# A change to a kernel

A Trainium2 kernel in raw Bass. Each change is traced through the code before it is run; then its result is given, and at the end why.

## The inputs

From the reference program:

~~~python
kernel_name = 'mk_flamingo_gated_d1_seqx_r8_a998d9'
~~~

The reference program's inputs, by name, type and shape:

~~~text
x: float32 [4, 256, 256]
ctx_1024: float32 [4, 256, 128]
g_xattn: float32 [1]
g_ffn: float32 [1]
L0_xattn_in_proj_w: float32 [256, 128]
L0_xattn_conv_w: float32 [256, 4]
L0_xattn_conv_b: float32 [256]
L0_xattn_x_proj_w: float32 [40, 256]
L0_xattn_dt_proj_w: float32 [256, 8]
L0_xattn_dt_proj_b: float32 [256]
L0_xattn_A_log: float32 [256, 16]
L0_xattn_D: float32 [256]
L0_ffn_gate_w: float32 [256, 8]
L0_ffn_w0: float32 [8, 256, 512]
L0_ffn_w1: float32 [8, 256, 512]
L0_ffn_wo: float32 [8, 512, 256]
L0_ffn_decoder_segment_ids: int32 [4, 256]
L0_ffn_decoder_positions: int32 [4, 256]
~~~

## The kernel

This version passes the check below. Parts that the changes do not touch are left out, as marked.

~~~python
from contextlib import ExitStack
import numpy as np
import concourse.bass as bass
from concourse import mybir
F32 = mybir.dt.float32
F32R = mybir.dt.float32r
I32 = mybir.dt.int32
U32 = mybir.dt.uint32
ALU = mybir.AluOpType
ACT = mybir.ActivationFunctionType
AX_X = mybir.AxisListType.X
P = 128
B, L, DX = 4, 256, 256
DM, DI, DS, DC, DR = 128, 256, 16, 4, 8
E, MH, TOPK = 8, 512, 2
TOK = B * L
NBLK = TOK // P
NQ = 2
# ... lines 19 to 21 left out
NT = NQ * DS * 2
SLOTS = (TOK * TOPK - E) // P + E
# ... lines 24 to 28 left out
ADD_NEXT_AT = 59
ROUTER_AT, LOGITS_AT, STATS_AT = 57, 60, (56, 57, 59)
RAW_AT, LOW_AT, ROOT_AT = 4, 3, 62
UNROLL = 6
WARM = 1
# ... lines 34 to 42 stand in the diff
RING = 4
C_RING = 4
def build(nc, x, ctx_1024, g_xattn, g_ffn, in_proj_w, conv_w, conv_b, x_proj_w, dt_proj_w, dt_proj_b,
          A_log, D, gate_w, w0, w1, wo, out):
    stack = ExitStack()
    with stack:
        def sb(name, shape, dt=F32):
            return stack.enter_context(nc.sbuf_tensor(name, shape, dt))
        def sem(name):
# ... lines 52 to 62 left out
        ctx_sb = early_part(NBLK * DM).rearrange("p (t d) -> p t d", t=NBLK)
# ... lines 64 to 80 left out
        zs = in_WO(2).rearrange("p e k n -> p (e k n)").rearrange("p (t d) -> p t d", t=NBLK)
        C_rep = in_WO(3).rearrange("p e k n -> p (e k n)").rearrange("p (r t) -> p r t", r=C_RING)
# ... lines 83 to 91 left out
        xn = u[:, :, :, :].rearrange("p q h t -> p (q h t)").rearrange("p (t d) -> p t d", t=NBLK)
        at_xs = nc.sbuf_base
        xs = sb("xs", [P, NBLK, DX])
        x_cols = xs[:, :, :].rearrange("p t (d k) -> p t k d", k=2)
        z_cols = zs.rearrange("p t (l r) -> p t r l", r=2)
        ident = sb("ident", [P, P])
        ones = sb("ones", [P, P])
        scaled_id = sb("scaled_id", [P, P])
        mean_mat = sb("mean_mat", [P, P])
        before = sb("before", [P, P])
# ... lines 102 to 110 left out
        stats = sb("stats", [P, 2, NBLK, 6])
        mv = sb("mv", [P, 2, NBLK, 2])
        vare = sb("vare", [P, 2, NBLK])
        std = sb("std", [P, 2, NBLK])
        rstd = sb("rstd", [P, 2, NBLK])
# ... lines 116 to 120 left out
        ended = lg[:, 0:SLOTS * E].rearrange("p (s e) -> p s e", e=E)
        gc, gc_gz = sb("gc", [P, 2, E]), sb("gc_gz", [P, 2, E])
        base = sb("base", [P, NBLK, E])
        logits = sb("logits", [P, NBLK, E])
        top = sb("top", [P, NBLK, 8])
        topi = sb("topi", [P, NBLK, 8], U32)
# ... lines 127 to 129 left out
        spare_id = sb("spare_id", [P, 1])
        hot = sb("hot", [P, NQ, TOPK, QBLK, E])
        mask = sb("mask", [P, E, NBLK])
        rank = sb("rank", [P, NBLK, E])
        carry = sb("carry", [P, E, NBLK])
        upto = sb("upto", [P, E, NBLK])
        iota_k = sb("iota_k", [P, E, NBLK])
        over = sb("over", [P, E, NBLK])
        tiles = sb("tiles", [P, E])
        tile_end = sb("tile_end", [P, E])
        first_slot = sb("first_slot", [P, E])
        iota_s = sb("iota_s", [P, SLOTS, E])
        iota_c = sb("iota_c", [P, 1, COLS])
        slot_f = sb("slot_f", [P, SLOTS])
        slot_tab = sb("slot_tab", [P, SLOTS], I32)
# ... lines 145 to 151 left out
        spare = sb("spare", [P, COLS])
        y_at = sb("y_at", [P, COLS], U32)
        x_at = sb("x_at", [P, COLS], U32)
        gap = sb("gap", [P, NBLK])
        egap = sb("egap", [P, NBLK])
        eden = sb("eden", [P, NBLK])
        wts = sb("wts", [P, NQ, TOPK, QBLK])
        w_at = sb("w_at", [P, COLS])
# ... lines 160 to 166 left out
        slot_w = overlay("slot_w", [P, 2, NQ * TOPK * QBLK, COLS], at_dA)
        w_hi, w_lo = (overlay(name, [P, NQ * TOPK * QBLK], at_dA + (6 + i) * 512) for i, name in enumerate(("w_hi", "w_lo")))
        slot_id = overlay("slot_id", [P, NQ * TOPK * QBLK, COLS], at_hC + 2 * DX * 4)
# ... lines 170 to 175 left out
        W0_hi, W1_hi = overlay("W0_hi", [P, E, 2, MH], at_W0_hi), overlay("W1_hi", [P, E, 2, MH], at_W1_hi)
# ... lines 177 to 179 left out
        PD = [stack.enter_context(nc.psum_tensor(f"PD{i}", [P, 512], F32)) for i in range(2)]
        PU = [stack.enter_context(nc.psum_tensor(f"PU{i}", [P, 512], F32)) for i in range(2)]
        PY = stack.enter_context(nc.psum_tensor("PY", [P, 2, QT], F32))
        PZ = [stack.enter_context(nc.psum_tensor(f"PZ{i}", [P, 512], F32)) for i in range(2)]
        bank = [PD[0][:, :], PD[1][:, :], PU[0][:, :], PU[1][:, :], PY[:, 0, :], PY[:, 1, :], PZ[0][:, :], PZ[1][:, :]]
        xprojT_ps = [bank[3][:, h * 64:h * 64 + DR + 2 * DS] for h in range(2)]
        dtwT_ps = [bank[3][0:DR, (h + 1) * P:(h + 2) * P] for h in range(2)]
        gc_ps = bank[3][:, 3 * P:3 * P + 2 * E]
        dt_w_ps = bank[6]
        inwT_ps = bank[0][:, 0:2 * P]
        XI = {(0, 0): bank[0], (1, 0): bank[2], (1, 1): bank[5]}
        CONV = bank[1]
        DRAW = [bank[i] for i in (6, 7, 6, 7)]
# ... lines 193 to 200 stand in the diff
        tapw_ok, ctxT_ps, ctxT_ok, ctxT_act, tapT_ps, tapT_ok = map(sem, ("tapw_ok", "ctxT_ps", "ctxT_ok", "ctxT_act", "tapT_ps", "tapT_ok"))
        smallT_ps, small_ok, Aexp_ok, Aneg_ok, sel_ok = map(sem, ("smallT_ps", "small_ok", "Aexp_ok", "Aneg_ok", "sel_ok"))
        tanh_ok, stats_ok, ln_var, rstd_ok, nmr_ok, zs_ok = map(sem, ("tanh_ok", "stats_ok", "ln_var", "rstd_ok", "nmr_ok", "zs_ok"))
        inwT_ps_ok, inwT_ok, xi_ps = map(sem, ("inwT_ps_ok", "inwT_ok", "xi_ps"))
        taps_ok = {(q, h): sem(f"taps_ok{q}{h}") for q, h in ((0, 0), (1, 0), (1, 1))}
        conv_ps, u_ok, xd_ps, dt_ok, bc_hi, bc_lo, draw_ps, abs_ok, relu_ok, sp_exp_ok, sp_ln_ok, one_plus, rest_ok = map(
            sem, ("conv_ps", "u_ok", "xd_ps", "dt_ok", "bc_hi", "bc_lo", "draw_ps", "abs_ok", "relu_ok", "sp_exp_ok", "sp_ln_ok",
                  "one_plus", "rest_ok"))
        delta_ok, du_ok = sem("delta_ok"), sem("du_ok")
        delta_ps, delta_copied, du_pool = map(sem, ("delta_ps", "delta_copied", "du_pool"))
        dec_clear, b_ps, c_ps, c_ok = sem("dec_clear"), sem("b_ps"), sem("c_ps"), sem("c_ok")
        diag_ok, gz_ok, x2_ps, logits_ok = sem("diag_ok"), sem("gz_ok"), sem("x2_ps"), sem("logits_ok")
        exp_done, dbu_done, scan_done, hc_done, y_done = map(sem, ("exp_done", "dbu_done", "scan_done", "hc_done", "y_done"))
        row_f_ok = sem("row_f_ok")
        x_stored, row_hot_ok, slot_id_ok, table_ps, y_at_ok, x_at_ok = map(
            sem, ("x_stored", "row_hot_ok", "slot_id_ok", "table_ps", "y_at_ok", "x_at_ok"))
        x2_ok, stats2_ok, ln_var2, rstd2_ok, nmr2_ok, xn_ok, logit_ps = map(
            sem, ("x2_ok", "stats2_ok", "ln_var2", "rstd2_ok", "nmr2_ok", "xn_ok", "logit_ps"))
        gc_ok, xT_turned, xT_kept, base_ps, base_kept = map(
            sem, ("gc_ok", "xT_turned", "xT_kept", "base_ps", "base_kept"))
# ... lines 221 to 227 stand in the diff
        dtwT_ok, dt_w_made, dt_w_ok, first_tap, base_ok = map(sem, ("dtwT_ok", "dt_w_made", "dt_w_ok", "first_tap", "base_ok"))
        relu_act, tap_act, gate_ps, gc_gz_ok, gz_id_ok = map(sem, ("relu_act", "tap_act", "gate_ps", "gc_gz_ok", "gz_id_ok"))
        x_in = [sem("x_in0"), sem("x_in1")]
        xT_ps, xT_ok, g_ps, u_ps, silu_ok, hid_ok, hidT_ps, hidT_ok, hidT_split, WO_ok, WO_split, y_ps, y_sb = map(
            sem, ("xT_ps", "xT_ok", "g_ps", "u_ps", "silu_ok", "hid_ok", "hidT_ps", "hidT_ok", "hidT_split", "WO_ok", "WO_split",
                  "y_ps", "y_sb"))
        y_out = [sem("y_out0"), sem("y_out1")]
        slot_hot_ok, wts_ok, slot_w_ok, w_at_ps, w_at_ok = map(sem, ("slot_hot_ok", "wts_ok", "slot_w_ok", "w_at_ps", "w_at_ok"))
        stored = sem("stored")
        block = stack.enter_context(nc.Block())
        u_made = (1, 3, 2, 4)
        def whole_part(i):
            w, e, k = SPLITS[i]
            return (W0, W1)[w][:, e, k, :]
        def hi_part(i):
            w, e, k = SPLITS[i]
            return (W0_hi, W1_hi)[w][:, e, k, :]
        def lo_part(i):
            w, e, k = SPLITS[i]
            return (W0_lo, W1_lo)[w][:, e, k, :]
        @block.sync
        def _(sp):
# ... lines 250 to 256 left out
            for i, gv in enumerate((g_xattn, g_ffn)):
                sp.dma_start(gates[:, i:i + 1], gv.rearrange("(a n) -> a n", a=1).to_broadcast((P, 1))).then_inc(ld["gates"], 16)
# ... lines 259 to 278 left out
            sp.wait_ge(hc_done, NT - 1)
            sp.wait_ge(exp_done, NT)
            sp.wait_ge(dbu_done, NT)
            load_WO(0)
            load_WO(1)
            sp.wait_ge(last_hc, 1)
# ... lines 285 to 290 left out
            for i in range(2):
                sp.wait_ge(y_out[i], 16 * ((SLOTS + 1 - i) // 2))
        @block.gpsimd
        def _(pool):
            pool.memset(ident[:, :], 0.0).then_inc(consts, 1)
            pool.wait_ge(consts, 1)
            pool.affine_select(out=ident[:, :], in_=ident[:, :], compare_op=ALU.not_equal, fill=1.0, base=0,
# ... lines 298 to 300 left out
            pool.tensor_tensor(sel[:, :], ident[:, BC_HI:BC_HI + 2 * DS], ident[:, BC_LO:BC_LO + 2 * DS], ALU.add).then_inc(sel_ok, 1)
            pool.memset(ones[:, :], 1.0).then_inc(consts, 1)
# ... lines 303 to 326 left out
            for h in range(2):
                pool.tensor_scalar(diag_D[:, h, :], ident[:, :], cols[:, 2, h:h + 1], None, ALU.mult).then_inc(diag_ok, 1)
            pool.wait_ge(tanh_ok, 1)
            pool.tensor_scalar(scaled_id[:, :], ident[:, :], tg[:, 0:1], None, ALU.mult).then_inc(gz_id_ok, 1)
            pool.wait_ge(gc_ok, 1)
            pool.tensor_scalar(gc_gz[:, :, :], gc[:, :, :], tg[:, 0:1], None, ALU.mult).then_inc(gc_gz_ok, 1)
            pool.wait_ge(Aexp_ok, 1)
            pool.tensor_scalar(Aneg[:, :, :], Aneg[:, :, :], -1.0, None, ALU.mult).then_inc(Aneg_ok, 1)
            def drive_input(c):
                pool.wait_ge(delta_copied, c)
                pool.wait_ge(u_ok, 2 * NQ)
                pool.tensor_tensor(du[c], delta[c], u[:, c // 2, c % 2, :], ALU.mult).then_inc(du_pool, 1)
# ... lines 339 to 341 left out
            def times_C(at, end):
                for n in range(at, end):
                    pair = n // 2
                    pool.wait_ge(c_ok, pair + 1)
# ... lines 346 to 348 left out
                    pool.tensor_tensor(hC[:, n % 2, :], states[:, n % RING, :], C_rep[:, pair % C_RING, :], ALU.mult).then_inc(hc_done, 1)
# ... lines 350 to 362 left out
            pool.wait_ge(x_at_ok, 1)
            def x_gather(s):
                if s >= 2:
                    pool.wait_ge(xT_ps, s - 1)
                pool.indirect_dma_start(out=x_tile[s % 2], out_offset=None, in_=x_rows,
                                        in_offset=bass.IndirectOffsetOnAxis(ap=x_at[:, s:s + 1], axis=0)).then_inc(x_in[s % 2], 16)
# ... lines 369 to 371 left out
            for s in range(SLOTS):
# ... lines 373 to 377 left out
                pool.indirect_dma_start(out=out, out_offset=bass.IndirectOffsetOnAxis(ap=y_at[:, s:s + 1], axis=0),
                                        in_=y_tile[s % 2], in_offset=None, compute_op=ALU.add).then_inc(y_out[s % 2], 16)
        @block.scalar
        def _(act):
# ... lines 382 to 388 left out
            act.activation(inwT, inwT_ps, ACT.Copy).then_inc(inwT_ok, 1)
            act.wait_ge(ctxT_ps, 2 * QB * NQ)
            act.wait_ge(ctxT_ok, 1)
            act.activation(ctxT[:, QB:, DC - 1:].rearrange("p b (l r) -> p b r l", r=2),
                           bank[5].rearrange("p (b r l) -> p b r l", b=QB, r=2), ACT.Copy).then_inc(ctxT_act, 1)
            act.wait_ge(tapT_ps, 1)
            act.activation(tapwT[:, 1, :, :].rearrange("p k e -> p (k e)"), bank[7], ACT.Copy).then_inc(tapT_ok, 1)
            act.wait_ge(ld["convw"], 16)
            def start_taps(h):
                act.wait_ge(xi_ps, h + 2)
                act.activation(u[:, 1, h, :], XI[1, h], ACT.Copy, scale=convw[:, h, DC - 1:DC]).then_inc(tap_act, 1)
            def root_first(q):
# ... lines 401 to 404 left out
                act.activation(rstd[:, 0, cut], std[:, 0, cut], ACT.Exp, scale=-0.5).then_inc(rstd_ok, 1)
            root_first(0)
            act.wait_ge(xi_ps, 1)
            act.activation(u[:, 0, 0, :], XI[0, 0], ACT.Copy, scale=convw[:, 0, DC - 1:DC]).then_inc(first_tap, 1)
# ... lines 409 to 412 left out
            act.activation(dt_w.rearrange("p h e -> p (h e)"), dt_w_ps, ACT.Copy).then_inc(dt_w_ok, 1)
            def normed(blocks):
                act.wait_ge(nmr2_ok, blocks[-1] // QBLK + 1)
                for i in blocks:
                    act.activation(xn[:, i, :], xs[:, i, :], ACT.Identity, bias=nmr[:, i:i + 1],
                                   scale=rstd[:, 1, i:i + 1]).then_inc(xn_ok, 1)
            def x2_out(b):
                act.wait_ge(x2_ps, b + 1)
                act.activation(xs[:, 2 * b:2 * b + 2, :].rearrange("p t d -> p (t d)"), PZ[b % QB][:, :], ACT.Copy).then_inc(x2_ok, 1)
            def delta_out(c):
                act.wait_ge(delta_ps, c)
                act.activation(delta[c], DRAW[c], ACT.Copy).then_inc(delta_copied, 1)
            def x_out(q):
                for k in range(2):
# ... lines 427 to 429 left out
                    act.activation(xT[:, k, :], PZ[k][:, :], ACT.Copy).then_inc(xT_kept, 1)
            def base_out(q):
                act.wait_ge(base_ps, q + 1)
                act.activation(base[:, q * QBLK:(q + 1) * QBLK, :].rearrange("p t e -> p (t e)"), PZ[0][:, 0:QBLK * E], ACT.Copy).then_inc(base_kept, 1)
            def upper(i):
                act.activation(hi_part(i), whole_part(i), ACT.Copy).then_inc(W_hi_ok, 1)
# ... lines 436 to 443 left out
            def silu_z(i):
                act.activation(zs[:, i, :], xs[:, i, :], ACT.Silu, bias=nmr[:, i:i + 1],
                               scale=rstd[:, 0, i:i + 1]).then_inc(zs_ok, 1)
# ... lines 447 to 470 left out
                if c >= 2:
                    act.wait_ge(rest_ok, c + 1)
                act.activation(sp_ln[c], sp_exp[c], ACT.Ln, bias=1.0).then_inc(sp_ln_ok, 1)
            def rows_hi(q):
# ... lines 475 to 480 stand in the diff
                    if n in X_OUT_AT:
                        x_out(X_OUT_AT.index(n))
                    if n in BASE_OUT_AT:
# ... lines 484 to 490 left out
                    if n in SPLIT_AT:
                        if n == SPLIT_AT[0]:
                            act.wait_ge(ld["w1"], 16 * E)
                        if SPLITS[SPLIT_AT.index(n)] == (0, 0, 0):
                            act.wait_ge(ld["w0"], 16 * E)
                            act.wait_ge(delta_copied, 3)
                            act.wait_ge(one_plus, 2 * NQ)
# ... lines 498 to 509 stand in the diff
                    if n >= 2:
                        act.wait_ge(scan_done, n - 1)
# ... lines 512 to 517 stand in the diff
                act.activation(std[:, 1, cut], vare[:, 1, cut], ACT.Ln).then_inc(ln_var2, 1)
                act.wait_ge(ln_var2, q + 1)
                act.activation(rstd[:, 1, cut], std[:, 1, cut], ACT.Exp, scale=-0.5).then_inc(rstd2_ok, 1)
            act.preload_act_table_set("natural_log_exp_and_others")
# ... lines 522 to 556 left out
            decay(16, NT)
            act.wait_ge(exp_done, NT)
            act.preload_act_table_set("silu_and_others")
            for i in (QBLK, QBLK + 2, QBLK + 1, QBLK + 3):
                silu_z(i)
            act.preload_act_table_set("natural_log_exp_and_others")
# ... lines 563 to 578 stand in the diff
            act.preload_act_table_set("silu_and_others")
            act.wait_ge(ld["wo"], 16 * E)
            act.wait_ge(x_stored, 16 * NQ)
            act.wait_ge(stored, 16 * NQ)
            def xT_out(s, i):
# ... lines 584 to 586 left out
                act.activation(xT_hi[i].rearrange("p k t -> p (k t)"), bank[6][:, i * DX:(i + 1) * DX], ACT.Copy).then_inc(xT_ok, 1)
            def silu(s, i):
# ... lines 589 to 591 left out
                act.activation(hid[:, i, :], bank[i][:, :], ACT.Silu).then_inc(silu_ok, 1)
            def hidT_out(s, i):
# ... lines 594 to 596 left out
                act.activation(hidT_hi[:, :, :].rearrange("p k t -> p (k t)"), bank[4 + i], ACT.Copy).then_inc(hidT_ok, 1)
            def WO_out(s, i):
                expert = act.value_load(slot_tab[0:1, bass.ds(s, 1)], min_val=0, max_val=E - 1)
                if not (isinstance(s, int) and s < 2):
                    act.wait_ge(y_ps, s - 1)
                for h in range(2):
                    cut = slice(2 * h, 2 * h + 2)
                    act.activation(WO_hi[i][:, cut, :].rearrange("p k n -> p (k n)"),
                                   WO[:, bass.ds(expert, 1), cut, :].rearrange("p o k n -> p (o k n)"), ACT.Copy).then_inc(WO_ok, 1)
            def y_out_of_bank(s, i, reused):
# ... lines 607 to 609 left out
                act.activation(y_tile[i], bank[7][:, i * DX:(i + 1) * DX], ACT.Copy,
                               scale=w_at[:, bass.ds(s, 1)]).then_inc(y_sb, 1)
            def expert_tile(s, i, reused):
                hidT_out(s, i)
                if not (isinstance(s, int) and s + 2 >= SLOTS):
# ... lines 615 to 617 left out
                if not (isinstance(s, int) and s + 1 >= SLOTS):
                    silu(s + 1, 1 - i)
                    WO_out(s + 1, 1 - i)
            act.wait_ge(slots_ok, 1)
# ... lines 622 to 628 left out
            with act.Fori(2, (SLOTS - 3) // 2) as t:
                for i in range(2):
                    expert_tile(2 * t + i, i, 16 * t + 16 * (i - 1))
            for s in range(SLOTS - 3, SLOTS - 1):
                expert_tile(s, s % 2, 16 * ((s - 1) // 2))
            y_out_of_bank(SLOTS - 2, SLOTS % 2, 16 * ((SLOTS - 2) // 2))
            hidT_out(SLOTS - 1, (SLOTS - 1) % 2)
            y_out_of_bank(SLOTS - 1, (SLOTS - 1) % 2, 16 * ((SLOTS - 1) // 2))
        @block.tensor
        def _(pe):
            pe.wait_ge(consts, 2)
            for _ in range(4):
                pe.matmul(bank[3][:, 0:P], ident[:, :], ident[:, :], start=True, stop=True)
            pe.wait_ge(consts, 3)
            for _ in range(2):
                pe.matmul(bank[3], ident[:, :], BC[:, 0, :].bitcast(F32), start=True, stop=True)
            pe.wait_ge(ld["ctx"], 16)
            for t in range(NBLK):
                pe.transpose(bank[4 + t // 4][:, (t % 4) * P:(t % 4 + 1) * P], ctx_sb[:, t, :], ident[:, :]).then_inc(ctxT_ps, 1)
            pe.wait_ge(ld["inw"], 16)
            for h in range(2):
                mm = pe.transpose(inwT_ps[:, h * P:(h + 1) * P], inw[:, h, :], ident[:, :])
# ... lines 651 to 703 left out
            def spread_B(pair):
                pe.wait_ge(bc_lo, pair // DS + 1)
                if pair:
                    pe.wait_ge(c_ok, pair)
                pe.matmul(BCR[pair % 2], sel[:, pair % DS:pair % DS + 1].to_broadcast((P, P)), BC[:, pair // DS, :], start=True, stop=True).then_inc(b_ps, 1)
            def spread_C(pair):
                pe.wait_ge(bc_lo, pair // DS + 1)
                if pair:
                    pe.wait_ge(dbu_done, 2 * pair)
                pe.matmul(BCR[(pair + 1) % 2], sel[:, DS + pair % DS:DS + pair % DS + 1].to_broadcast((P, P)), BC[:, pair // DS, :], start=True, stop=True).then_inc(c_ps, 1)
            def sum_states(n):
# ... lines 715 to 720 left out
                if n == NT - 1:
                    pe.wait_ge(last_hc, 1)
                else:
                    pe.wait_ge(hc_done, n + 1)
                pe.matmul(PY[:, h, :], ident[:, :], hC[:, n % 2, :], start=False, stop=(m == DS - 1)).then_inc(y_done, 1)
            def through(at, end):
                for n in range(at, end):
                    ahead = n // 2 + 2
                    if ahead < NT // 2 and n % 2 == 0:
                        spread_C(ahead)
                    sum_states(n)
                    if ahead + 1 < NT // 2 and n % 2 == 0:
                        spread_B(ahead + 1)
            def delta_sum(c):
                pe.wait_ge(rest_ok, c + 1)
                pe.wait_ge(neg_ok, 2)
                pe.matmul(DRAW[c], ident[:, :], sp_relu[c], start=True, stop=False)
                pe.matmul(DRAW[c], neg_id[:, :], sp_rest[c], start=False, stop=False)
                pe.wait_ge(sp_ln_ok, c + 1)
                pe.matmul(DRAW[c], ident[:, :], sp_ln[c], start=False, stop=True).then_inc(delta_ps, 1)
            def first_delta_sum(c):
                pe.wait_ge(neg_ok, 2)
                pe.wait_ge(relu_act, c)
                pe.wait_ge(abs_ok, c + 1)
                pe.matmul(DRAW[c], ident[:, :], sp_relu[c], start=True, stop=False)
                pe.wait_ge(sp_ln_ok, c + 1)
                pe.matmul(DRAW[c], ident[:, :], sp_ln[c], start=False, stop=False)
                pe.wait_ge(rest_ok, c + 1)
                pe.matmul(DRAW[c], neg_id[:, :], sp_rest[c], start=False, stop=True).then_inc(delta_ps, 1)
            def turn_x(q):
# ... lines 751 to 754 left out
                for k in range(2):
                    for r in range(QBLK):
                        mm = pe.transpose(PZ[k][:, r * P:(r + 1) * P], x_cols[:, q * QBLK + r, k, :], ident[:, :])
# ... lines 758 to 765 left out
            def add_x(q, r):
# ... lines 767 to 772 left out
                for l in range(2):
                    pe.matmul(PZ[r][:, l * DX:(l + 1) * DX], ident[:, :], xs[:, q * QBLK + 2 * r + l, :], start=(l == 0), stop=False)
# ... lines 775 to 790 left out
                        mm = pe.matmul(LOGITS[q][h][:, at:at + E], z_cols[:, q * QBLK + 2 * (r // 2) + h, r % 2, :],
                                       gc_gz[:, h, :], start=True, stop=True)
                    mm.then_inc(logit_ps, 1)
            def ranks():
# ... lines 795 to 808 stand in the diff
            pe.wait_ge(delta_copied, 1)
            x_dbl(1)
            spread_C(1)
            spread_B(2)
            through(0, RAW_AT)
            pe.wait_ge(bc_lo, 2)
            delta_raw(3)
            through(RAW_AT, SUM_AT[0] + 1)
            delta_sum(2)
            through(SUM_AT[0] + 1, SUM_AT[1] + 1)
            delta_sum(3)
            through(SUM_AT[1] + 1, TURN_X_AT[0] + 1)
            turn_x(0)
            through(TURN_X_AT[0] + 1, BASE_AT[0] + 1)
            base_logits(0)
            through(BASE_AT[0] + 1, TURN_X_AT[1] + 1)
            turn_x(1)
            through(TURN_X_AT[1] + 1, BASE_AT[1] + 1)
            base_logits(1)
            at = BASE_AT[1] + 1
            for r in range(QB):
                through(at, ADD_X_AT[r] + 1)
                add_x(0, r)
                at = ADD_X_AT[r] + 1
            for r in range(QB):
                through(at, ADD_GZ_AT[r] + 1)
                add_gz(0, r)
                at = ADD_GZ_AT[r] + 1
            through(at, ROUTER_AT + 1)
            router(0)
# ... lines 839 to 851 stand in the diff
            pe.wait_ge(W_hi_ok, 1)
            router(1)
            for r in range(QB):
                add_gz(1, r)
            pe.wait_ge(dbu_done, NT)
            pe.wait_ge(c_ok, NT // 2)
            ranks()
            pe.wait_ge(neg_ok, 2)
            pe.wait_ge(gz_ok, 2 * NQ)
            pe.wait_ge(logits_ok, 2 * NQ)
# ... lines 862 to 868 stand in the diff
                if j % 4 == 0:
                    pe.wait_ge(row_hot_ok, j // 4 + 1)
                mm = pe.matmul(TABLE[:, 0:COLS], row_hot[:, j, :], slot_id[:, j, :], start=(j == 0), stop=(j == n - 1))
            mm.then_inc(table_ps, 1)
            low_part(3)
            pe.wait_ge(slot_w_ok, 2)
            for j in range(n):
                mm = pe.matmul(bank[5][:, 0:2 * COLS].rearrange("p (i s) -> p i s", i=2), row_hot[:, j, :], slot_w[:, :, j, :], start=(j == 0), stop=(j == n - 1))
            mm.then_inc(w_at_ps, 1)
            pe.wait_ge(slots_ok, 1)
            def x_turn(s, i, loaded):
# ... lines 880 to 882 left out
                for k in range(2):
                    mm = pe.transpose(bank[6][:, i * DX + k * P:i * DX + (k + 1) * P], x_tile[i][:, k * P:(k + 1) * P], ident[:, :])
# ... lines 885 to 893 left out
            def gate(s, i, expert):
# ... lines 895 to 897 left out
                product(W0_hi, W0_lo, bank[0:2], i, expert, g_ps, split=s + 1)
            def up(s, i, expert):
                if not (isinstance(s, int) and s < 2):
                    pe.wait_ge(hid_ok, s - 1)
                product(W1_hi, W1_lo, bank[2:4], i, expert, u_ps)
            def hid_turn(s, i):
# ... lines 904 to 908 left out
                for k in range(4):
                    mm = pe.transpose(bank[4 + i][:, k * P:(k + 1) * P], hid[:, i, k * P:(k + 1) * P], ident[:, :])
                mm.then_inc(hidT_ps, 1)
            def down(s, i):
# ... lines 913 to 916 left out
                for n, (x, w) in enumerate(((hidT_hi, WO_hi[i]), (hidT_hi, WO_lo[i]), (hidT_lo, WO_hi[i]))):
# ... lines 918 to 921 left out
                    for k in range(4):
                        mm = pe.matmul(bank[7][:, i * DX:(i + 1) * DX], x[:, k, :], w[:, k, :],
                                       start=(n == 0 and k == 0), stop=(n == 2 and k == 3))
                mm.then_inc(y_ps, 1)
            def expert_of(s):
                return pe.value_load(slot_tab[0:1, bass.ds(s, 1)], min_val=0, max_val=E - 1)
# ... lines 928 to 939 left out
            pe.wait_ge(W_lo_pool, EARLY + len(POOL_SPLITS))
            pe.wait_ge(W_lo_dve, len(DVE_SPLITS))
            pe.wait_ge(W_lo_act, len(PE_SPLITS))
# ... lines 943 to 958 left out
        def _(dve):
# ... lines 960 to 962 left out
            for k in range(DC):
                dve.tensor_scalar(tapw[:, 1, k, :], inw[:, 1, :], convw[:, 1, k:k + 1], None, ALU.mult).then_inc(tapw_ok, 1)
            dve.wait_ge(ctxT_ps, 2 * QB)
            dve.tensor_copy(ctxT[:, 0:QB, DC - 1:].rearrange("p b (l r) -> p b r l", r=2),
                            bank[4].rearrange("p (b r l) -> p b r l", b=QB, r=2)).then_inc(ctxT_ok, 1)
# ... lines 968 to 971 left out
            def first_variance(q):
# ... lines 973 to 978 left out
                dve.tensor_scalar(vare[:, 0, cut], mv[:, 0, cut, 1], EPS, None, ALU.add).then_inc(stats_ok, 1)
            def first_mean(q):
                cut = slice(q * QBLK, (q + 1) * QBLK)
                dve.wait_ge(rstd_ok, q + 1)
                dve.scalar_tensor_tensor(out=nmr[:, cut], in0=mv[:, 0, cut, 0], scalar=-1.0, in1=rstd[:, 0, cut],
                                         op0=ALU.mult, op1=ALU.mult).then_inc(nmr_ok, 1)
            def taps(q, h):
# ... lines 986 to 991 left out
                for back in range(1, DC):
                    if back > 1:
                        dve.wait_ge(taps_ok[q, h], back - 1)
                    if back == 2 and not q:
                        dve.wait_ge(smallT_ps, 1)
                        dve.tensor_copy(dtwT[:, :, :].rearrange("r h e -> r (h e)"), bank[3][0:DR, P:3 * P]).then_inc(dtwT_ok, 1)
                    dve.scalar_tensor_tensor(out=q_u[:, :, back:], in0=xi[:, :, 0:L - back], scalar=convw[:, h, DC - 1 - back:DC - back],
                                             in1=q_u[:, :, back:], op0=ALU.mult, op1=ALU.add).then_inc(taps_ok[q, h], 1)
# ... lines 1000 to 1015 left out
            def relu(c):
                dve.wait_ge(draw_ps, c + 1)
                dve.tensor_scalar(sp_relu[c], DRAW[c], cols[:, 1, c % 2:c % 2 + 1], 0.0, ALU.add, ALU.max).then_inc(relu_ok, 1)
                dve.wait_ge(relu_ok, c + 1)
                dve.scalar_tensor_tensor(out=sp_exp[c], in0=sp_relu[c], scalar=-2.0, in1=DRAW[c], op0=ALU.mult, op1=ALU.add).then_inc(abs_ok, 1)
            def rounding(c):
                if c < 2:
                    dve.wait_ge(sp_exp_ok, c + 1)
                    dve.tensor_scalar(sp_rest[c], sp_exp[c], 1.0, None, ALU.add).then_inc(one_plus, 1)
# ... lines 1025 to 1027 left out
            def delta_sum(c):
                dve.wait_ge(sp_ln_ok, c + 1)
                dve.wait_ge(base_ok, 1)
                dve.tensor_tensor(delta[c], sp_relu[c], sp_ln[c], ALU.add).then_inc(delta_ok, 1)
            def drive_input(c):
# ... lines 1033 to 1036 left out
                dve.tensor_tensor(du[c], delta[c], u[:, c // 2, c % 2, :], ALU.mult).then_inc(du_ok, 1)
# ... lines 1038 to 1048 left out
            def drive(n):
                q, pair, h = n // (2 * DS), n // 2, n % 2
                dve.wait_ge(b_ps, pair + 1)
                dve.wait_ge(du_pool if q else du_ok, h + 1)
                if n >= RING:
                    dve.wait_ge(hc_done, n - RING + 1)
                dve.tensor_tensor(states[:, n % RING, :], BCR[pair % 2], du[2 * q + h], ALU.mult).then_inc(dbu_done, 1)
            def scan(n):
                dve.wait_ge(exp_done, n + 1)
                dve.wait_ge(dbu_done, n + 1)
                dve.tensor_tensor_scan(states[:, n % RING, :], DEC[n % 2], states[:, n % RING, :], 0.0,
                                       ALU.mult, ALU.add).then_inc(scan_done, 1)
            def through(at, end):
                for n in range(at, end):
                    if n + 1 < NT:
                        drive(n + 1)
                    scan(n)
            def gated(q, h):
                it = 2 * q + h
                dve.wait_ge(y_done, NT // NQ * q + 2 * DS - 1 + h)
# ... lines 1069 to 1072 left out
                dve.tensor_tensor(zh, PY[:, h, :].rearrange("p (r l) -> p r l", r=QB), zh, ALU.mult).then_inc(gz_ok, 1)
# ... lines 1074 to 1079 left out
            def variance(q):
# ... lines 1081 to 1086 left out
                dve.tensor_scalar(vare[:, 1, cut], mv[:, 1, cut, 1], EPS, None, ALU.add).then_inc(stats2_ok, 1)
            def normed(q):
                cut = slice(q * QBLK, (q + 1) * QBLK)
                dve.wait_ge(rstd2_ok, q + 1)
                dve.scalar_tensor_tensor(out=nmr[:, cut], in0=mv[:, 1, cut, 0], scalar=-1.0, in1=rstd[:, 1, cut],
                                         op0=ALU.mult, op1=ALU.mult).then_inc(nmr2_ok, 1)
            steps = [0]
            def link(ins):
                ins.then_inc(route, 1)
                steps[0] += 1
                dve.wait_ge(route, steps[0])
# ... lines 1098 to 1103 left out
            def logits_of(q):
                cut = slice(q * QBLK, (q + 1) * QBLK)
                dve.wait_ge(base_kept, q + 1)
                for h in range(2):
# ... lines 1108 to 1110 left out
                    dve.tensor_tensor(logits[:, cut, :].rearrange("p t e -> p (t e)"), LOGITS[q][h][:, h * 64:h * 64 + QBLK * E],
                                      (logits if h else base)[:, cut, :].rearrange("p t e -> p (t e)"), ALU.add).then_inc(logits_ok, 1)
# ... lines 1113 to 1120 left out
            def chosen_two(found):
                which = iota_e[:, :, :].rearrange("p (o t) e -> p o t e", o=1).to_broadcast((P, NQ, QBLK, E))
                need(found)
                for k in range(TOPK):
                    chosen = mark(dve.tensor_tensor(hot[:, :, k, :, :], which, topi[:, :, k:k + 1].rearrange("p (q t) o -> p q t o", q=NQ).to_broadcast((P, NQ, QBLK, E)), ALU.is_equal))
                need(chosen)
                dve.tensor_tensor(mask[:, :, :].rearrange("p e (q t) -> p q t e", q=NQ), hot[:, :, 0, :, :], hot[:, :, 1, :, :], ALU.add).then_inc(mask_ok, 1)
                dve.wait_ge(mask_ok, 1)
                dve.tensor_tensor_scan(upto[:, :, :].rearrange("p e t -> p (e t)"), carry[:, :, :].rearrange("p e t -> p (e t)"),
                                       mask[:, :, :].rearrange("p e t -> p (e t)"), 0.0, ALU.mult, ALU.add).then_inc(mask_sum, 1)
# ... lines 1131 to 1134 left out
            def rows_hot(j):
                rf = row_f[:, :, :, :].rearrange("p q k t -> p (q k t)")[:, 4 * j:4 * j + 4].rearrange("p (n o) -> p n o", o=1).to_broadcast((P, 4, P))
                ri = iota_row[:, :].rearrange("p (o r) -> p o r", o=1).to_broadcast((P, 4, P))
                dve.wait_ge(row_f_ok, 1)
# ... lines 1139 to 1147 stand in the diff
                tiled = mark(dve.tensor_reduce(tiles[:, :], over[:, :, :], AX_X, ALU.add))
                row_stat(7)
                need(tiled)
                ends = mark(dve.tensor_tensor_scan(tile_end[:, :], ones[:, 0:E], tiles[:, :], 0.0, ALU.mult, ALU.add))
                dve.wait_ge(stats2_ok, 2 * QBLK + 1 + QBLK)
                dve.bn_aggr(mv[:, 1, 4, :], stats[:, 1, 4, :]).then_inc(stats2_ok, 1)
                need(ends)
# ... lines 1155 to 1160 stand in the diff
                need(placed)
                at_all = rank[:, :, :].rearrange("p (q t) e -> p q (t e)", q=NQ)
                for k in range(TOPK):
                    chosen = mark(dve.tensor_tensor(picked[:, :, k, :, :].rearrange("p q t e -> p q (t e)"), hot[:, :, k, :, :].rearrange("p q t e -> p q (t e)"), at_all, ALU.mult))
                dve.bn_aggr(mv[:, 1, 7, :], stats[:, 1, 7, :]).then_inc(stats2_ok, 1)
                need(chosen)
                summed = mark(dve.tensor_reduce(rank_f[:, :, :, :].rearrange("p q k t -> p (q k t)"), picked[:, :, :, :, :].rearrange("p q k t e -> p (q k t) e"), AX_X, ALU.add))
                dve.wait_ge(stats2_ok, 2 * QBLK + 1 + 2 * QBLK)
                dve.tensor_scalar(vare[:, 1, QBLK:], mv[:, 1, QBLK:, 1], EPS, None, ALU.add).then_inc(stats2_ok, 1)
# ... lines 1170 to 1172 left out
                in_tile = mark(dve.tensor_scalar(row_i[:, :, :, :], rank_i[:, :, :, :], P - 1, None, ALU.bitwise_and))
                slots = mark(dve.tensor_scalar(tile_i[:, :, :, :], rank_i[:, :, :, :], P.bit_length() - 1, None, ALU.logical_shift_right))
                need(in_tile)
                dve.tensor_copy(row_f[:, :, :, :], row_i[:, :, :, :]).then_inc(row_f_ok, 1)
                need(slots)
# ... lines 1178 to 1191 stand in the diff
            drive_input(1)
            drive(1)
            through(1, LOW_AT)
            rows_lo(1)
# ... lines 1196 to 1198 left out
            through(LOW_AT, 8)
            rounding(2)
            first_mean(1)
            through(8, 14)
            rounding(3)
            through(14, GATE_AT[0])
            gated(0, 0)
            through(GATE_AT[0], GATE_AT[1])
            gated(0, 1)
            through(GATE_AT[1], STATS_AT[0])
            row_stats(0, 0)
            through(STATS_AT[0], STATS_AT[1])
            row_stats(0, 1)
            through(STATS_AT[1], STATS_AT[2])
# ... lines 1213 to 1219 stand in the diff
            dve.tensor_tensor(hC[:, 1, :], states[:, (NT - 1) % RING, :], C_rep[:, (NT // 2 - 1) % C_RING, :], ALU.mult).then_inc(last_hc, 1)
# ... lines 1221 to 1233 stand in the diff
            by_q = lambda t: t[:, :].rearrange("p (q t) -> p q t", q=NQ)
            link(dve.tensor_scalar(wts[:, :, 0, :], by_q(eden), tg[:, 1:2], None, ALU.mult))
            link(dve.tensor_tensor(wts[:, :, 1, :], wts[:, :, 0, :], by_q(egap), ALU.mult))
            of_wts = wts[:, :, :, :].rearrange("p q k t -> p (q k t)")
            dve.tensor_copy(w_hi[:, :], of_wts).then_inc(w_hi_ok, 1)
            dve.wait_ge(w_hi_ok, 1)
# ... lines 1240 to 1260 stand in the diff
                dve.tensor_tensor(xT_lo[i].rearrange("p k t -> p (k t)"), bank[6][:, i * DX:(i + 1) * DX],
                                  xT_hi[i].rearrange("p k t -> p (k t)"), ALU.subtract).then_inc(xT_split, 1)
            def hidden(s, i):
                dve.wait_ge(silu_ok, s + 1)
                dve.wait_ge(u_ps, s + 1)
                dve.tensor_tensor(hid[:, i, :], bank[2 + i][:, :], hid[:, i, :], ALU.mult).then_inc(hid_ok, 1)
            def split_hidT(s, i):
                dve.wait_ge(hidT_ok, s + 1)
                dve.tensor_tensor(hidT_lo[:, :, :].rearrange("p k t -> p (k t)"), bank[4 + i],
                                  hidT_hi[:, :, :].rearrange("p k t -> p (k t)"), ALU.subtract).then_inc(hidT_split, 1)
            def split_WO(s, i):
                expert = dve.value_load(slot_tab[0:1, bass.ds(s, 1)], min_val=0, max_val=E - 1)
# ... lines 1273 to 1280 left out
            dve.tensor_copy(w_at[:, :], bank[5][:, 0:COLS]).then_inc(w_at_ok, 1)
            dve.wait_ge(w_at_ok, 1)
            dve.tensor_tensor(w_at[:, :], w_at[:, :], bank[5][:, COLS:2 * COLS], ALU.add).then_inc(w_at_ok, 1)
            split_x(1, 1)
            hidden(0, 0)
            with dve.Fori(0, (SLOTS - 3) // 2) as t:
# ... lines 1287 to 1292 left out
            for s in range(SLOTS - 3, SLOTS):
                split_WO(s, s % 2)
                split_hidT(s, s % 2)
                if s + 2 < SLOTS:
                    split_x(s + 2, s % 2)
                if s + 1 < SLOTS:
# ... lines 1299 to 1302 left out
def kernel(**inputs):
# ... lines 1304 to 1311 left out
    out = nc.dram_tensor("out", (TOK + P, DX), F32, kind="ExternalOutput").ap()
    build(nc, *args, out)
    result = run_bass_kernel_spmd(nc, [arrays], core_ids=[0])
    return result.results[0]["out"][:TOK].reshape(B, L, DX)
~~~

## The check

Each version is built for the chip and then run in the instruction-level simulator with its race detector on. The run must end, and the outputs must be finite and agree with the reference within bounds. A version can fail by a data race, a semaphore race, a deadlock, NaN or inf, wrong values, a read of memory that it has not written, or a refusal by the build. The simulator fills memory that was never written with NaN and refuses most reads of bytes that still belong to an earlier tile.

## Change 1, to the kernel above

~~~diff
--- before.py
+++ after.py
@@ -34,9 +34,9 @@
 SPLITS = tuple((w, e, k) for w, experts in ((1, range(6)), (0, range(E)), (1, range(6, E))) for e in experts for k in range(2))
 SPLIT_AT = tuple(range(4, 58, 3))
 EARLY = len(SPLIT_AT)
-UPPER_AT = (56, 57, 59, 60, 62)
-POOL_SPLITS = tuple(range(EARLY, EARLY + 4)) + tuple(range(EARLY + 9, EARLY + 12))
-PE_SPLITS = tuple(range(EARLY + 5, EARLY + 9))
+UPPER_AT = (50, 53, 56, 57, 59, 60, 62)
+POOL_SPLITS = tuple(range(EARLY, EARLY + 4)) + tuple(range(EARLY + 5, EARLY + 8))
+PE_SPLITS = tuple(range(EARLY + 8, EARLY + 12))
 DVE_SPLITS = (EARLY + 4,) + tuple(range(EARLY + 12, len(SPLITS)))
 COLS = SLOTS + SLOTS % 2
 BC_HI, BC_LO = 32, 64
@@ -193,8 +193,9 @@
         XD = [bank[i][0:BC_LO + 2 * DS, :] for i in (4, 7)]
         DEC, BCR = bank[0:2], bank[2:4]
         LOGITS, RANKS = ((bank[7], bank[7]), (bank[0], bank[1])), bank[2]
+        COUNT = bank[5]
         TABLE = bank[3]
-        SPLIT = [bank[i] for i in (4, 0, 1, 4)]
+        SPLIT = [bank[i] for i in (4, 0, 1, 7)]
         x_rows = nc.dram_tensor("x_rows", [TOK, DX], F32, kind="Internal").ap()
         ld = {n: sem("ld_" + n) for n in ("ctx", "inw", "convw", "small", "cols", "gate", "A", "x0", "x1", "gates", "w0", "w1", "wo")}
         consts = sem("consts")
@@ -221,7 +222,7 @@
         route, mask_ok, rank_ps, egap_ok, slots_ok = map(
             sem, ("route", "mask_ok", "rank_ps", "egap_ok", "slots_ok"))
         W_hi_ok, W_lo_pool, W_lo_dve, xT_split = map(sem, ("W_hi_ok", "W_lo_pool", "W_lo_dve", "xT_split"))
-        W_lo_ps, W_lo_act, last_hc, mask_sum = map(sem, ("W_lo_ps", "W_lo_act", "last_hc", "mask_sum"))
+        W_lo_ps, W_lo_act, last_hc, mask_sum, count_ps = map(sem, ("W_lo_ps", "W_lo_act", "last_hc", "mask_sum", "count_ps"))
         w_hi_ok, w_lo_ok = sem("w_hi_ok"), sem("w_lo_ok")
         gap_ok = sem("gap_ok")
         neg_ok = sem("neg_ok")
@@ -475,6 +476,11 @@
                 act.wait_ge(xd_ps, q + 1)
                 act.wait_ge(consts, 3)
                 act.activation(BC[0:BC_LO + 2 * DS, q, :], XD[q], ACT.Copy).then_inc(bc_hi, 1)
+            def keep_C(pair):
+                act.wait_ge(c_ps, pair + 1)
+                if pair >= C_RING:
+                    act.wait_ge(hc_done, 2 * (pair - C_RING + 1))
+                act.activation(C_rep[:, pair % C_RING, :], BCR[(pair + 1) % 2], ACT.Copy).then_inc(c_ok, 1)
             def decay(at, end):
                 for n in range(at, end):
                     q, pair, h = n // (2 * DS), n // 2, n % 2
@@ -498,12 +504,9 @@
                         upper(SPLIT_AT.index(n))
                     if n in UPPER_AT:
                         upper(EARLY + UPPER_AT.index(n))
-                    if h == 0:
-                        act.wait_ge(c_ps, pair + 1)
-                        if pair >= C_RING:
-                            act.wait_ge(hc_done, 2 * (pair - C_RING + 1))
-                        act.activation(C_rep[:, pair % C_RING, :], BCR[(pair + 1) % 2], ACT.Copy).then_inc(c_ok, 1)
-                    if n:
+                    if h == 0 and n:
+                        keep_C(pair)
+                    if q or h:
                         act.wait_ge(delta_copied, 2 * q + h)
                     else:
                         act.wait_ge(delta_ok, 1)
@@ -512,6 +515,8 @@
                     act.activation(DEC[n % 2].rearrange("p (b l) -> p b l", b=QB)[:, :, 1:L],
                                    delta[2 * q + h].rearrange("p (b l) -> p b l", b=QB)[:, :, 1:L],
                                    ACT.Exp, scale=Aneg[:, h, pair % DS:pair % DS + 1]).then_inc(exp_done, 1)
+                    if n == 0:
+                        keep_C(pair)
             def root(q):
                 cut = slice(q * QBLK, (q + 1) * QBLK)
                 act.wait_ge(stats2_ok, (q + 1) * (2 * QBLK + 1))
@@ -563,16 +568,16 @@
             act.wait_ge(b_ps, NT // 2)
             act.wait_ge(c_ps, NT // 2)
             normed(range(QBLK))
+            for i in range(EARLY + len(UPPER_AT), EARLY + 9):
+                upper(i)
             x2_out(2)
             x2_out(3)
-            for i in range(EARLY + len(UPPER_AT), EARLY + 9):
+            for i in range(EARLY + 9, len(SPLITS)):
                 upper(i)
             root(1)
             normed(range(QBLK, NBLK))
             act.wait_ge(gap_ok, 1)
             act.activation(egap[:, :], gap[:, :], ACT.Exp).then_inc(egap_ok, 1)
-            for i in range(EARLY + 9, len(SPLITS)):
-                upper(i)
             for j in range(len(PE_SPLITS)):
                 act.wait_ge(W_lo_ps, j + 1)
                 act.activation(lo_part(PE_SPLITS[j]), SPLIT[j], ACT.Copy).then_inc(W_lo_act, 1)
@@ -795,14 +800,14 @@
                 pe.wait_ge(mask_ok, 1)
                 pe.matmul(RANKS[:, 0:E * NBLK], before[:, :], mask[:, :, :].rearrange("p e t -> p (e t)"), start=True, stop=False)
                 pe.wait_ge(mask_sum, 1)
-                pe.matmul(RANKS[:, 0:E * NBLK], ones[:, :], upto[:, :, :].rearrange("p e t -> p (e t)"), start=False, stop=False)
-                pe.matmul(RANKS[:, E * NBLK:E * NBLK + E], ones[:, :], upto[:, :, NBLK - 1], start=False, stop=True).then_inc(rank_ps, 1)
+                pe.matmul(COUNT[:, 0:E], ones[:, :], upto[:, :, NBLK - 1], start=True, stop=True).then_inc(count_ps, 1)
+                pe.matmul(RANKS[:, 0:E * NBLK], ones[:, :], upto[:, :, :].rearrange("p e t -> p (e t)"), start=False, stop=True).then_inc(rank_ps, 1)
             pe.wait_ge(sel_ok, 1)
             pe.wait_ge(consts, 7)
             spread_B(0)
-            first_delta_sum(1)
             pe.wait_ge(gc_ok, 1)
             spread_C(0)
+            first_delta_sum(1)
             spread_B(1)
             pe.wait_ge(relu_ok, 1)
             delta_raw(2)
@@ -839,13 +844,12 @@
             at = ROUTER_AT + 1
             through(at, ADD_NEXT_AT + 1)
             add_x(1, 0)
-            through(ADD_NEXT_AT + 1, NT)
+            through(ADD_NEXT_AT + 1, NT - 2)
             add_x(1, 1)
+            through(NT - 2, NT)
             def low_part(j):
                 i = PE_SPLITS[j]
                 pe.wait_ge(W_hi_ok, i + 1)
-                if j >= 3:
-                    pe.wait_ge(W_lo_act, j - 2)
                 pe.matmul(SPLIT[j], ident[:, :], whole_part(i), start=True, stop=False)
                 pe.matmul(SPLIT[j], neg_id[:, :], hi_part(i).bitcast(F32), start=False, stop=True).then_inc(W_lo_ps, 1)
             pe.wait_ge(scan_done, NT)
@@ -862,7 +866,7 @@
             for j in range(3):
                 low_part(j)
             for _ in range(WARM):
-                pe.matmul(bank[5], ident[:, :], W1_hi[:, 0, 0, :].bitcast(F32), start=True, stop=True)
+                pe.matmul(TABLE, ident[:, :], W1_hi[:, 0, 0, :].bitcast(F32), start=True, stop=True)
             pe.wait_ge(slot_id_ok, 1)
             n = NQ * TOPK * QBLK
             for j in range(n):
@@ -1139,9 +1143,9 @@
                 dve.tensor_tensor(row_hot[:, 4 * j:4 * j + 4, :], ri, rf, ALU.is_equal).then_inc(row_hot_ok, 1)
             def places():
                 n = NQ * TOPK * QBLK
-                dve.wait_ge(rank_ps, 1)
+                dve.wait_ge(count_ps, 1)
                 dve.wait_ge(consts, 16)
-                count = RANKS[:, E * NBLK:E * NBLK + E].rearrange("p (e o) -> p e o", o=1).to_broadcast((P, E, NBLK))
+                count = COUNT[:, 0:E].rearrange("p (e o) -> p e o", o=1).to_broadcast((P, E, NBLK))
                 exceeded = mark(dve.tensor_tensor(over[:, :, :], count, iota_k[:, :, :], ALU.is_gt))
                 row_stat(6)
                 need(exceeded)
@@ -1155,6 +1159,7 @@
                 starts = mark(dve.tensor_tensor(first_slot[:, :], tile_end[:, :], tiles[:, :], ALU.subtract))
                 dve.bn_aggr(mv[:, 1, 5, :], stats[:, 1, 5, :]).then_inc(stats2_ok, 1)
                 need(starts)
+                dve.wait_ge(rank_ps, 1)
                 placed = mark(dve.scalar_tensor_tensor(out=rank[:, :, :].rearrange("p t e -> p e t"), in0=first_slot[:, :].rearrange("p (e o) -> p e o", o=1).to_broadcast((P, E, NBLK)),
                                                        scalar=float(P), in1=RANKS[:, 0:E * NBLK].rearrange("p (e t) -> p e t", e=E), op0=ALU.mult, op1=ALU.add))
                 dve.bn_aggr(mv[:, 1, 6, :], stats[:, 1, 6, :]).then_inc(stats2_ok, 1)
@@ -1178,14 +1183,14 @@
                 link(dve.tensor_copy(slot_of[:, :], tile_i[:, :, :, :].rearrange("p q k t -> p (q k t)")))
                 wide = lambda t: t.rearrange("p (n o) -> p n o", o=1).to_broadcast((P, n, COLS))
                 dve.tensor_tensor(slot_w[:, 0, :, :], iota_c[:, :, :].to_broadcast((P, n, COLS)), wide(slot_of[:, :]), ALU.is_equal).then_inc(slot_hot_ok, 1)
+                normed(1)
+                dve.wait_ge(rstd2_ok, NQ)
+                dve.tensor_tensor(gap[:, :], gap[:, :], rstd[:, 1, :], ALU.mult).then_inc(gap_ok, 1)
                 rows_hot(0)
                 dve.wait_ge(slot_hot_ok, 1)
                 dve.tensor_tensor(slot_id[:, :, :], slot_w[:, 0, :, :].bitcast(F32), wide(result_id[:, :, :, :].rearrange("p q k t -> p (q k t)")), ALU.mult).then_inc(slot_id_ok, 1)
                 for j in range(1, 4):
                     rows_hot(j)
-                normed(1)
-                dve.wait_ge(rstd2_ok, NQ)
-                dve.tensor_tensor(gap[:, :], gap[:, :], rstd[:, 1, :], ALU.mult).then_inc(gap_ok, 1)
             drive(0)
             scan(0)
             first_stat(QBLK + 1)
@@ -1213,7 +1218,9 @@
             variance(0)
             through(STATS_AT[2], LOGITS_AT)
             logits_of(0)
-            through(LOGITS_AT, NT)
+            through(LOGITS_AT, NT - 1)
+            normed(0)
+            through(NT - 1, NT)
             dve.wait_ge(c_ok, NT // 2)
             dve.wait_ge(y_done, NT - 2)
             dve.wait_ge(scan_done, NT)
@@ -1221,13 +1228,23 @@
             best_two(0)
             gated(1, 0)
             gated(1, 1)
-            normed(0)
             lower(DVE_SPLITS[:1])
             logits_of(1)
             chosen_two(best_two(1))
             link(dve.tensor_tensor(gap[:, :], top[:, :, 1], top[:, :, 0], ALU.subtract))
             row_stats(1, 0)
             places()
+            link(dve.tensor_tensor(ended[:, :, :], iota_s[:, :, :],
+                                   tile_end[:, :].rearrange("p (o e) -> p o e", o=1).to_broadcast((P, SLOTS, E)), ALU.is_ge))
+            link(dve.tensor_reduce(slot_f[:, :], ended[:, :, :], AX_X, ALU.add))
+            link(dve.tensor_scalar(slot_f[:, :], slot_f[:, :], float(E - 1), None, ALU.min))
+            dve.tensor_copy(slot_tab[:, :], slot_f[:, :]).then_inc(slots_ok, 1)
+            dve.wait_ge(table_ps, 1)
+            link(dve.tensor_scalar(spare[:, :], TABLE[:, 0:COLS], 0.0, spare_id[:, 0:1], ALU.is_equal, ALU.mult))
+            dve.scalar_tensor_tensor(out=y_at[:, :], in0=TABLE[:, 0:COLS], scalar=-1.0, in1=spare[:, :],
+                                     op0=ALU.add, op1=ALU.add).then_inc(y_at_ok, 1)
+            dve.wait_ge(y_at_ok, 1)
+            dve.tensor_scalar(x_at[:, :], y_at[:, :], TOK - 1, None, ALU.bitwise_and).then_inc(x_at_ok, 1)
             dve.wait_ge(egap_ok, 1)
             link(dve.tensor_scalar(eden[:, :], egap[:, :], 1.0, None, ALU.add))
             link(dve.reciprocal(eden[:, :], eden[:, :]))
@@ -1240,21 +1257,10 @@
             dve.tensor_tensor(w_lo[:, :], of_wts, w_hi[:, :], ALU.subtract).then_inc(w_lo_ok, 1)
             wide_w = lambda t: t[:, :].bitcast(F32).rearrange("p (n o) -> p n o", o=1).to_broadcast((P, NQ * TOPK * QBLK, COLS))
             hot_w = slot_w[:, 0, :, :].bitcast(F32)
-            dve.wait_ge(table_ps, 1)
-            link(dve.tensor_scalar(spare[:, :], TABLE[:, 0:COLS], 0.0, spare_id[:, 0:1], ALU.is_equal, ALU.mult))
-            dve.scalar_tensor_tensor(out=y_at[:, :], in0=TABLE[:, 0:COLS], scalar=-1.0, in1=spare[:, :],
-                                     op0=ALU.add, op1=ALU.add).then_inc(y_at_ok, 1)
-            dve.wait_ge(y_at_ok, 1)
-            dve.tensor_scalar(x_at[:, :], y_at[:, :], TOK - 1, None, ALU.bitwise_and).then_inc(x_at_ok, 1)
             dve.wait_ge(w_lo_ok, 1)
             dve.tensor_tensor(slot_w[:, 1, :, :], hot_w, wide_w(w_lo), ALU.mult).then_inc(slot_w_ok, 1)
             dve.wait_ge(slot_w_ok, 1)
             dve.tensor_tensor(slot_w[:, 0, :, :], hot_w, wide_w(w_hi), ALU.mult).then_inc(slot_w_ok, 1)
-            link(dve.tensor_tensor(ended[:, :, :], iota_s[:, :, :],
-                                   tile_end[:, :].rearrange("p (o e) -> p o e", o=1).to_broadcast((P, SLOTS, E)), ALU.is_ge))
-            link(dve.tensor_reduce(slot_f[:, :], ended[:, :, :], AX_X, ALU.add))
-            link(dve.tensor_scalar(slot_f[:, :], slot_f[:, :], float(E - 1), None, ALU.min))
-            dve.tensor_copy(slot_tab[:, :], slot_f[:, :]).then_inc(slots_ok, 1)
             lower(DVE_SPLITS[1:])
             def split_x(s, i):
                 dve.wait_ge(xT_ok, s + 1)
~~~

### Trace

1. The hunks, in order.
   - `UPPER_AT` grows from 5 to 7 entries. `POOL_SPLITS` and `PE_SPLITS` are re-divided.
   - `COUNT` is new on bank 5, and `SPLIT[3]` moves from bank 4 to bank 7.
   - The semaphore `count_ps` is added.
   - `keep_C` becomes a function on ACT. At n=0 it runs after the Exp.
   - The ACT tail moves `upper` calls ahead of `x2_out`, `root(1)` and `egap`.
   - `ranks()` writes the expert count to bank 5, before the second RANKS matmul.
   - PE issues `spread_C(0)` before `first_delta_sum(1)`, and `add_x(1, 1)` before `through(62, 64)`. A `W_lo_act` wait goes from `low_part`. The warm matmul moves to `TABLE`, bank 3.
   - `places()` on DVE waits `count_ps`, later `rank_ps`. `normed(1)` and `gap` move up, `normed(0)` goes before scan 63, and the slot table and address work precede the weights.

2. Split arithmetic. `SPLIT_AT` is 4, 7, ..., 55, so EARLY=18. `SPLITS` has 12+16+4=32 entries. Pool takes 18-21 and 23-25, PE 26-29, DVE 22, 30 and 31, so every index from 18 to 31 appears once. ACT issues 18-24 at n=50, 53, 56, 57, 59, 60, 62, then 25-26, then 27-31. That is ascending, so `W_hi_ok >= i + 1` still means part i. The PE wait `EARLY + len(POOL_SPLITS)` stays 25, and PE and DVE totals stay 4 and 3. None of the new n values is in `SPLIT_AT`, whose nearby entries are 49, 52 and 55.

3. Do the earlier `upper` writes hit live bytes under `W0_hi`? The overlay addresses are left out. The printed guard for the first W0 part (index 12, n=40) is `delta_copied, 3` and `one_plus, 2 * NQ`, and parts 18-22 followed it with no printed new guard. Parts 23 and 24 now precede the tail's `b_ps` and `c_ps` waits, and 25 and 26 precede `x2_out`. Whether `BC`, `states` or `hC` lies beneath these parts is not printed. For 27-31, `x2_out(3)` comes first; it follows PE's second-half add of gz, hence DVE's `gated(1, 1)` and the last scan. The risk on 23-26 stays open, without evidence of a fault.

4. First trips of `decay`. At n=0 ACT waits `delta_ok, 1`, runs Exp, then `keep_C(0)` waits `c_ps, 1`. PE runs `spread_B(0)`, waits `gc_ok`, runs `spread_C(0)`, `first_delta_sum(1)`, then `spread_B(1)`, which waits `c_ok, 1`. DVE's delta 0 needs neither C nor `c_ok`, so no cycle shows. At n=1 ACT waits `delta_copied, 1`. At n=2, `q or h` is false, so the already met `delta_ok, 1` is waited. At n=32 q=1 and it is `delta_copied, 2`. At n=62 `keep_C(31)` waits `c_ps, 32` and `hc_done, 56`. Each pair is kept once, giving `c_ok` 32.

5. Does `spread_C(0)` overwrite bank 3 too soon? `gc_ps` is there and `gc_ok` is waited. The x-projection and dt weights turned in that bank had to be copied out before the products behind `bc_lo` and the draws. The producer of `gc_ok` is left out, so its place relative to ACT's sp_ln work is unseen; the printed lines show no loop.

6. `COUNT` in bank 5, which is `PY[:, 1, :]`. DVE reads it in `gated(1, 1)`. `ranks()` waits `mask_ok, 1` and `mask_sum, 1`, both raised later on DVE's FIFO queue. The states' PE writes come earlier on the same queue. COUNT uses `start=True`; by the Trainium skill's PSUM page that clears bits only in its own bank, so the open RANKS group in bank 2 keeps its partial sum. RANKS then runs with `start=False, stop=True`. DVE reads bank 5 while PE may write bank 2: no shared bank. The later weight matmul in bank 5 waits `slot_w_ok, 2`, after `places()` has read COUNT. `placed` reads RANKS after `rank_ps, 1`.

7. The warm matmul now writes bank 3. PE has waited `dbu_done, 64` and `c_ok, 32`, so both readers of BCR are done. The table group starts afresh with `start=(j == 0)` on the same queue, so the warm result does not enter the table.

8. Bank 7 for `low_part(3)`: part 29 waits `W_hi_ok, 30`. ACT raises that after `x2_out(3)`, the last reader of PZ[1], and ScalarE's queue is strict FIFO. LOGITS[0] readers are closed by `logits_ok, 2 * NQ`. The removed wait protected the reuse of bank 4; now banks 4, 0, 1, 7 are distinct and nothing is reused. Expert use of bank 7 by `down` comes after `W_lo_act, 4`. Banks 0 and 1 held LOGITS[1], closed by the same `logits_ok` wait; bank 4 is closed by `gz_ok, 4`.

9. `add_x(1, 1)` before state 62 writes bank 7 while the scans run. Its own waits are left out. `logits_of(0)` sits after DVE scan 59, and PE reaches this point after `hc_done, 62`, which needs scans 60 and 61 behind `logits_of(0)`. So bank 7 has been read. `x2_out(1)` had to precede the first-half row statistics. No wait runs back to state 62.

10. Is `normed(0)` before scan 63 a deadlock? It waits `rstd2_ok, 1`. The tail of ACT prints no `root(0)`, and `ROOT_AT` is 62, so the call lies in the left-out lines of `decay`. DVE has passed scan 62, needing `exp_done, 63`, and `variance(0)` ran after scan 58, so ACT can supply it. `nmr[:, 0:4]` is no longer needed by the tail's `silu_z`, which reads columns 4-7.

11. Tail cycle check. ACT: `x2_out(2..3)`, parts 27-31, `root(1)` waiting `stats2_ok, 18`. DVE raises 18 in `places()`, which needs `count_ps` from PE `ranks()`, issued before any `low_part`. DVE then waits `rstd2_ok, 2`, gives `gap_ok`, then the row one-hots. PE's low parts need only uppers 27-29, then the table. DVE waits `table_ps`, and only afterwards `egap_ok`; ACT needs nothing from that section. `slot_w[:, 0]` keeps the one-hot until `slot_id` has read it. The moved `ended` chain reads `tile_end`, finished in `places()`, and each step is linked. No cycle.

12. Ranking: no certain fault is found. The riskiest new writes are the earlier `upper` parts 23-26, whose aliasing is unseen; a race there would be the first failure. For the printed accesses, COUNT in bank 5 is the boldest, closed by `mask_ok` behind `gated(1, 1)`. The forecast is a pass.

Verdict before the run: it passes the check (chance of passing: 73 in 100).

### Result

The version passed the check. It also gave the right result on a Trainium2 chip.

## Why change 1 passed

A near version failed with a data race:

~~~text
PsumBankConflict: PSUM bank conflict (core 0): PE WRITE(PY) and the earlier DVE READ(PY) both use PSUM bank 5, partitions 0-31, and nothing orders them: the earlier instruction is DVE instruction #228 and engine PE is only synchronized with DVE instructions through #224.
Prior Instruction I-3658 : DVE TensorTensor wait:S[consts]>=16 out=[dt.float32@over_set:[[64, 128], [1, 64]]] in=[dt.float32@PY_set+512:[[1024, 128], [1, 8], [0, 8]], dt.float32@iota_k_set:[[64, 128], [1, 64]]] op=AluOpType.is_gt  update:S[route]++1
[cut]
~~~

From that version to this one:

~~~diff
--- before.py
+++ after.py
@@ -867,5 +867,5 @@
                 low_part(j)
             for _ in range(WARM):
-                pe.matmul(bank[5], ident[:, :], W1_hi[:, 0, 0, :].bitcast(F32), start=True, stop=True)
+                pe.matmul(TABLE, ident[:, :], W1_hi[:, 0, 0, :].bitcast(F32), start=True, stop=True)
             pe.wait_ge(slot_id_ok, 1)
             n = NQ * TOPK * QBLK
~~~

The easiest place to break was bank 5. `COUNT = bank[5]` makes DVE read that bank in `places()`, where `dve.wait_ge(count_ps, 1)` orders the read after PE's write. The reverse order matters as well: PE's next write to bank 5 must follow the DVE read.

In the near version that next write was the warm matmul into `bank[5]`. Before it, PE had waited on `mask_ok` and `mask_sum`, which precede `places()` on DVE, and on `W_hi_ok` from ACT. None of these covers the count comparison. The message says so: DVE #228, the `is_gt` on `PY_set+512` and `iota_k_set`, is later than #224, the last DVE instruction PE is synchronized with. The message does not number the PE write; the warm matmul is the only line that differs.

Now the warm matmul writes `TABLE`, bank 3, whose BCR readers are closed by `dbu_done, NT` and `c_ok, NT // 2`. The next PE write to bank 5 waits on `slot_w_ok, 2`, which DVE raises after `places()`.

The rule comes from the message and from the Trainium skill's PSUM page: two engines on one bank and quadrant must be ordered, whatever the columns. Before the change the warm matmul in bank 5 was safe because the count lay in RANKS, bank 2, and `gz_ok, 2 * NQ` covered DVE's gated reads of bank 5.

The trace in hindsight. The forecast was right. Steps 6 and 7 decided it: the weight matmul in bank 5 is held by `slot_w_ok, 2` and the warm matmul writes bank 3. Step 7 did not say that the same matmul in bank 5 would have met the count read.

Step 11 is false in "PE's low parts need only uppers 27-29": the three before the table are parts 26, 27 and 28, with waits at 27, 28 and 29; part 29 comes after the table.

Step 2 is false in "That is ascending, so `W_hi_ok >= i + 1` still means part i". Parts 15, 16 and 17 are issued at n=49, 52 and 55, while parts 18 and 19 are now issued at n=50 and 53. The order is 15, 18, 16, 19, 17, 20, so a count of 17 does not cover part 16 and a count of 18 does not cover part 17. The printed waits of `low_part`, at 27 to 30, still cover their parts, because all of 0 to 19 are done at a count of 20. The lines that split parts 16 and 17 are left out, and the check reported no race there.

Step 3 left the aliasing of the earlier `upper` parts open, and steps 5, 9 and 10 leaned on left-out lines. The simulator reported no fault there, and the chip gave the right result in its run.

To carry over. When a PSUM result moves to another bank, check every later write to that bank, warm-up matmuls with unused output included, for a wait that covers the new read.
